# A change to a kernel

A Trainium2 kernel in raw Bass. Each change is traced through the code before it is run; then its result is given, and at the end why.

## The inputs

From the reference program:

~~~python
kernel_name = 'mk_vit_tower_d1_tok_img256_r4_9300f0'
~~~

The reference program's inputs, by name, type and shape:

~~~text
x: float32 [4, 1, 1024, 64]
L0_tok_d_gamma_batched: float32 [1024, 1024]
L0_tok_Wq: float32 [64, 64]
L0_tok_bq: float32 [64]
L0_tok_Wk: float32 [64, 64]
L0_tok_bk: float32 [64]
L0_tok_Wv: float32 [64, 64]
L0_tok_bv: float32 [64]
L0_tok_Wo: float32 [64, 64]
L0_tok_bo: float32 [64]
L0_tok_prelu_a: float32 []
L0_attn_Wx: float32 [64, 128]
L0_attn_bx: float32 [128]
L0_attn_Wbc: float32 [64, 256]
L0_attn_bbc: float32 [256]
L0_attn_Wd: float32 [64, 128]
L0_attn_bd: float32 [128]
L0_attn_Wy: float32 [128, 64]
L0_attn_by: float32 [64]
L0_ffn_gate_w: float32 [64, 16]
L0_ffn_gate_b: float32 [16]
L0_ffn_w1: float32 [16, 64, 128]
L0_ffn_w2: float32 [16, 64, 128]
L0_ffn_w3: float32 [16, 128, 64]
~~~

## The kernel

This version passes the check below. Parts that the changes do not touch are left out, as marked.

~~~python
from contextlib import ExitStack
import concourse.bass as bass
from concourse import mybir
F32 = mybir.dt.float32
BF16 = mybir.dt.bfloat16
I32 = mybir.dt.int32
ALU = mybir.AluOpType
ACT = mybir.ActivationFunctionType
AX_X = mybir.AxisListType.X
PE_ENGINE = mybir.EngineType.PE
SP_ENGINE = mybir.EngineType.SP
P = 128
NB, T, D = 4, 1024, 64
CH = 128
NE, HID = 16, 128
HALVES, UNITS = 2, 4
LAST = UNITS - 1
BH = NB // HALVES
CW = T // 2
JT = T // P
UT = BH * CW // P
TT = UT // BH
STEPS = JT
ALL_STEPS = UNITS * STEPS
DENSE_UNIT = 3
ROUTED_UNITS = (0, 1, 2)
PARTS = len(ROUTED_UNITS)
GB = 4
PAIRS = GB // 2
OWN = NE
OWN_GROUPS = OWN // GB
SHARED = 2 * UT
GROUPS = (OWN + SHARED) // GB
ROUTED = PARTS * GROUPS
def part_of(u):
    return ROUTED_UNITS.index(u)
def part_and_group(n):
    return divmod(n, GROUPS)
SHARED_NO = {n: i for i, n in enumerate(n for n in range(ROUTED) if part_and_group(n)[1] >= OWN_GROUPS)}
SHARED_AT = {i: n for n, i in SHARED_NO.items()}
DENSE = 2 * NE
ALL_GROUPS = ROUTED + DENSE
ALL_PAIRS = ALL_GROUPS // 2
EPS = 1e-5
LAST_TILES = 4
COMBINES = UT // LAST_TILES
D0, X0, B0, C0, SSMCOLS = 0, 128, 256, 384, 512
BK, BQ, BX, BB, BC, BD, PRELU, BO, BY, NVEC = 0, 1, 2, 3, 4, 5, 6, 7, 8, 9
NEG_A, NEG_BO, HALF_BD, NDER = 0, 1, 2, 3
VW, VB, VO, VCOLS = 0, 128, 256, 320
CG = P + 2 * NE
BEAT = {
    "relu": (1, 1), "sq1": (2, 2), "std1": (2, 4), "tanh_table": (6, 4), "turned": (4, 4), "tanh": (14, 6),
    "keep": (15, 11), "half": (21, 21), "sqrt_table": (14, 15), "sq2": (18, 18), "std2": (18, 18), "h": (20, 21),
    "center1": (2, 2), "turn": (5, 6), "d": (7, 7), "x": (8, 8), "b": (10, 12), "c": (12, 14), "out": (15, 16),
    "center2": (16, 17), "turn_h": (21, 19), "count": (24, 21), "owner_row": (28, 14), "prelu": (0, 0),
    "var1": (0, 3), "scale1": (5, 4), "xs": (9, 10), "bx": (11, 12), "scan0": (12, 14), "scan1": (12, 15),
    "read": (13, 15), "residual": (14, 15), "var2": (17, 18), "scale2": (18, 18), "rows2": (18, 1),
    "logits": (19, 18), "mark0": (19, 19), "one0": (22, 19), "mark1": (22, 20), "one1": (22, 21), "place": (26, 24),
    "slots": (26, 24), "spread": (26, 27), "owners": (31, 35), "weights": (24, 22), "dispatch": (4, 22),
}
ROUTING = ("count", "owner_row", "place", "slots", "spread", "owners")
DENSE_WORK = ("dispatch",)
MIX_LAG = 1
MIX_BUFS = 3
PV_LAG = 3
UB = 2 * STEPS
BEATS = UNITS * UB - 2 + PV_LAG + max(last for _, last in BEAT.values()) + 1
FIRST_PROJ_BEAT = 2
PROJ1_BEATS = {5: "V", 7: "K0", 8: "Q0", 9: "K1", 10: "Q1"}
GATE_W_BEAT = 12
SLOT_BUFS = 2
ACT_BUFS = 4
WEIGHTS_AFTER = (-2, -2, -2, -2, 1, 3, 3, 6, 7, 7, 8, 8)
GIVEN_PAIR = 6
FIRST_SPREAD = 8
X_PAIR = 4
FFN_BEAT = 62
FFN_RATES = (4, 4, 0, 1, 1, 0, 2, 1, 1, 0, 2, 0, 1, 0, 1, 0, 0, 0, 1, 2, 1, 2, 4, 0, 3, 0, 1)
POOL_ORDER = ("s0", "s1", "s2", "g0", "g1", "g2")
PIECES = 4
WEIGHT_BUFS = 8
RES_BUFS = 2
SPLIT = 3
LEAD = 2
DENSE_RUNS = (0, 0, 0, 32)
FIRST_TURN = 18
def items():
    order, e = [], 0
    for r, n in enumerate(DENSE_RUNS):
        order += [("dense", k) for k in range(e, e + n)]
        e += n
        if r < PARTS:
            order += [("routed", g) for g in range(r * GROUPS, (r + 1) * GROUPS)]
    return order
ITEMS = items()
ROUTED_POS = [ITEMS.index(("routed", g)) for g in range(ROUTED)]
DENSE_POS = [ITEMS.index(("dense", k)) for k in range(DENSE)]
COMBINE_AFTER = (11, 13, 15, 17, 21, 24)
WARM = 30
def unit_end(u):
    return UB * (u + 1) - 2 + PV_LAG
def due(name, m):
    units = ROUTED_UNITS if name in ROUTING else (DENSE_UNIT,) if name in DENSE_WORK else range(UNITS)
    return [u for u in units if m - unit_end(u) == BEAT[name][u == LAST]]
def scores_at(m):
    step = m // 2 if m % 4 == 2 else (m + 1) // 2
    return [step] if m % 4 in (2, 3) and 0 < step < ALL_STEPS else []
def pv_at(m):
    step = 2 * (m // 4 - 1) + m % 4
    return [step] if m % 4 < 2 and 0 <= step < ALL_STEPS else []
def piece_at(n):
    return n // PIECES - LEAD, n % PIECES
def expert_pieces_at(m):
    k = m - FFN_BEAT
    if not 0 <= k < len(FFN_RATES):
        return []
    first = sum(FFN_RATES[:k])
    return [piece_at(i) for i in range(first, first + FFN_RATES[k])]
def routed_pair(i):
    kind, g = ITEMS[2 * i] if 0 <= i < ALL_PAIRS else ("", 0)
    return g // 2 if kind == "routed" else None
END_AT = tuple(DENSE_POS[(c + 1) * NE - 1] // 2 + 1 for c in range(2))
TURN_AT = (max(END_AT[0] + 1, FIRST_TURN), END_AT[1])
ADD_AT = (TURN_AT[0] + 1, TURN_AT[1])
EARLY_PIECES = sum(len(expert_pieces_at(m)) for m in range(BEATS))
def out_order():
    order = []
    routed = [(u, m) for u in ROUTED_UNITS for m in range(COMBINES)]
    for n in range(ALL_PAIRS + 2):
        order += [part for part, at in zip(routed, COMBINE_AFTER) if at == n]
        if n in ADD_AT:
            order.append((DENSE_UNIT, ADD_AT.index(n)))
    return order
OUT_ORDER = out_order()
def build_layer(nc, xT, dgT, wqk, vecs, wssm, wgate, rows, wvo, wy, w12, w3, out):
    with ExitStack() as ctx:
        def sb(name, shape, dt=F32):
            return ctx.enter_context(nc.sbuf_tensor(name, shape, dt))
        def sem(name):
            return ctx.enter_context(nc.semaphore(name))
        slots_dram = [nc.dram_tensor(f"slots{r}", [GROUPS * GB * P, D], F32).ap() for r in range(PARTS)]
        results_dram = [nc.dram_tensor(f"results{r}", [GROUPS * GB * P, D], F32).ap() for r in range(PARTS)]
        xs = sb("xs", [P, HALVES, T])
        kq = sb("kq", [P, HALVES, 2, T])
        dg = sb("dg", [P, 2, JT, CW])
        v = sb("v", [P, HALVES, JT, BH, D])
        mixed = sb("mixed", [P, MIX_BUFS, BH, CW])
        hT = sb("hT", [P, 2, CW])
        squares = sb("squares", [P, UT, D])
        n1 = sb("n1", [P, UT, D])
        n2 = sb("n2", [P, 2, UT, D])
        nT = sb("nT", [P, CW])
        relu_neg = nT
        stats = sb("stats", [P, 2, 3, UT])
        tnh = sb("tnh", [P, BH, CW])
        keep = sb("keep", [P, BH, CW])
        drive = sb("drive", [P, BH, CW])
        read = tnh
        state = sb("state", [P, BH, 2, CW])
        h = sb("h", [P, UNITS, UT, D])
        wqk_sb = sb("wqk_sb", [P, 2 * P])
        wssm_sb = sb("wssm_sb", [P, SSMCOLS])
        wgate_sb = sb("wgate_sb", [P, 2 * NE])
        cg = sb("cg", [P, CG])
# ... lines 166 to 180 left out
        before = sb("before", [P, P], BF16)
# ... lines 182 to 186 left out
        zeros = sb("zeros", [P, 256])
        logits = sb("logits", [P, UT, NE])
        best = sb("best", [P, 2, UT])
        top = sb("top", [P, 2, UT, NE])
# ... lines 191 to 204 left out
        weight = sb("weight", [P, UNITS, UT, 2])
        slots = sb("slots", [P, SLOT_BUFS, 2 * GB, D])
        slots_t = sb("slots_t", [P, 2, 2 * PAIRS, P])
        silu = sb("silu", [P, 2, 2, PAIRS * P])
# ... lines 209 to 211 left out
        nT2 = sb("nT2", [P, CW])
        dispatch = sb("dispatch", [P, 2, UT, NE])
        pick = xs[:, 0, :].bitcast(BF16).rearrange("p (e m) -> p e m", e=NE)
        spare_xs = xs[:, 1, :].bitcast(BF16)
# ... lines 216 to 220 left out
        ring = ctx.enter_context(nc.psum_tensor("ring", [P, 4, CW], F32))
        acc = ctx.enter_context(nc.psum_tensor("acc", [P, CW], F32))
        side = ctx.enter_context(nc.psum_tensor("side", [P, 2, CW], F32))
        turn = ctx.enter_context(nc.psum_tensor("turn", [P, CW], F32))
# ... lines 225 to 249 left out
        slot_done, owner_done = sem("slot_done"), sem("owner_done")
        spread_done, owner_row = sem("spread_done"), sem("owner_row")
        diff_done, half_done = sem("diff_done"), sem("half_done")
        raw_taken, scale_done = sem("raw_taken"), sem("scale_done")
# ... lines 254 to 269 left out
        def unit_of(u):
            return u // 2, u % 2
        def load_of_dg(th, j):
            return ld_dg[4 * th + j // 2]
        def rows_b(b):
            return slice(b * D, (b + 1) * D)
        def slots_bank(i):
            return ring[:, i, :] if i < 2 else acc[:, :]
        result_bank = turn[:, :]
        sum_bank = side[:, 0, 0:CW // 2]
        x_bank = side[:, 0, :]
        given_bank = side[:, 1, :]
        def spread_bank(e):
            if e % 2 == 1:
                return side[:, 1, :]
            return side[:, 0, :] if e < NE // 2 else acc[:, :]
        def turned_sum(c):
            return side[:, 1, 0:GB * D]
        def cg_tiles():
            return side[:, :, 0:2 * CG].rearrange("p k (t c) -> p k t c", c=CG)
        def count_bank(u):
            return turn[:, 0:(UT + 1) * NE]
        def owner_bank(u):
            return turn[0:1, CW - SHARED:CW]
        def own_expert(block):
            return NE - 1 - block
        def hidden_banks(n):
            return ring[:, 2 * (n % 2):2 * (n % 2) + 2, :]
        def tiles(bank):
            return bank.rearrange("p (i d) -> p i d", d=D)
        KQ_ORDER = ("K0", "Q0", "K1", "Q1")
        def kq_bank(hh, name):
            if hh == 0:
                return side[:, 0 if name[0] == "K" else 1, :]
            return {"K0": turn[:, :], "Q0": side[:, 0, :], "K1": side[:, 1, :], "Q1": turn[:, :]}[name]
        def v_bank(hh, c):
            return (turn[:, :], acc[:, :])[c] if hh == 0 else side[:, c, :]
        def kq_part(hh, name):
            c = int(name[1])
            return kq[:, hh, 0 if name[0] == "K" else 1, c * CW:(c + 1) * CW]
        @block.sync
        def _(sp):
            def load_x(hh, c):
                sp.dma_start(xs[:, hh, c * CW:(c + 1) * CW],
                             xT[hh * BH:(hh + 1) * BH, :, c * CW:(c + 1) * CW].rearrange("b d t -> (b d) t")
                             ).then_inc(ld_x[hh][c], 16)
            def load_dg(th, jj):
                sp.dma_start(dg[:, th, 2 * jj:2 * jj + 2, :],
                             dgT[2 * jj * P:(2 * jj + 2) * P, th * CW:(th + 1) * CW]
                             .rearrange("(a p) t -> p a t", p=P)).then_inc(ld_dg[4 * th + jj], 16)
# ... lines 320 to 340 left out
            def load_slots(i):
                r, g = part_and_group(2 * i)
                if g == 0:
                    sp.wait_ge(scattered[r], 16 * 2 * UT)
                if i >= SLOT_BUFS:
                    sp.wait_ge(sturned, i - SLOT_BUFS + 1)
                sp.dma_start(slots[:, i % SLOT_BUFS, :, :],
                             slots_dram[r][g * GB * P:(g + 2) * GB * P, :]
                             .rearrange("(n p) c -> p n c", p=P)).then_inc(ld_slots[i % SLOT_BUFS], 16)
            def load_weights(k):
                r, g = part_and_group(SHARED_AT[k])
                if g == OWN_GROUPS:
                    sp.wait_ge(owner_done, r + 1)
                _, owner = nc.values_load_multi_w_load_instructions(
                    owner_i[0:1, k * GB:(k + 1) * GB], engines=[SP_ENGINE], min_val=0, max_val=NE - 1,
                    skip_runtime_bounds_check_because="the owner of a block is at most NE - 1")
                if k >= WEIGHT_BUFS:
                    sp.wait_ge(hid_done, ROUTED_POS[SHARED_AT[k - WEIGHT_BUFS]] + 1)
                for j in range(GB):
                    sp.dma_start(w12_shared[rows_b(j % 2), k % WEIGHT_BUFS, j // 2, :],
                                 w12[bass.ds(owner[j] * D, D), :]).then_inc(ld_shared[k % WEIGHT_BUFS], 16)
# ... lines 362 to 369 left out
            def out_tiles(u, i0, n_tiles, b):
                hh, c = unit_of(u)
                t0, nt = c * TT + i0 // BH, n_tiles // BH
                sp.dma_start(
                    out[hh * BH + b, t0 * P:(t0 + nt) * P, :].rearrange("(t p) d -> p t d", p=P),
                    h[:, u, i0:i0 + n_tiles, :].rearrange("p (t b) d -> p t b d", b=BH)[:, :, b, :]).then_inc(out_done, 16)
            done = 0
            for u, m in OUT_ORDER:
                if u == DENSE_UNIT:
                    sp.wait_ge(summed, m + 1)
                else:
                    done += 1
                    sp.wait_ge(combined, done)
# ... lines 383 to 386 left out
        def _(pool):
            n = [0]
            def link(ins):
                n[0] += 1
                ins.then_inc(consts_pool, 1)
                pool.wait_ge(consts_pool, n[0])
# ... lines 393 to 425 left out
            def scatter(u):
                r = part_of(u)
                pool.wait_ge(zeroed, 16 * PARTS)
                pool.wait_ge(norm_done[1], u + 1)
                pool.wait_ge(slot_done, r + 1)
                for i in range(UT):
                    for k in range(2):
                        pool.indirect_dma_start(
                            out=slots_dram[r], out_offset=bass.IndirectOffsetOnAxis(ap=slot_i[:, r, k, i:i + 1], axis=0),
                            in_=n2[:, u % 2, i, :], in_offset=None).then_inc(scattered[r], 16)
            def gather(u):
                r = part_of(u)
                for i in range(RES_BUFS):
                    pool.wait_ge(stored[i], 16 * ((r + 1) * GROUPS // 2 // RES_BUFS))
                for i in range(UT):
                    for k in range(2):
                        pool.indirect_dma_start(
                            out=back_v[:, r, i, k, :], out_offset=None, in_=results_dram[r],
                            in_offset=bass.IndirectOffsetOnAxis(ap=slot_i[:, r, k, i:i + 1], axis=0)
                        ).then_inc(gathered[r * COMBINES + i // LAST_TILES], 16)
            for name in POOL_ORDER:
                u = int(name[1])
                if name[0] == "s":
                    scatter(u)
                else:
                    gather(u)
        @block.scalar
        def _(s):
            def take_kq(hh, name):
                n = 4 * hh + KQ_ORDER.index(name)
                s.wait_ge(kq_proj, n + 1)
                col = BK if name[0] == "K" else BQ
                s.activation(kq_part(hh, name), kq_bank(hh, name), ACT.Identity, bias=vec[:, col:col + 1]).then_inc(kq_done, 1)
            def relus(u):
                s.wait_ge(pv_done, (u + 1) * STEPS)
                if u >= 1:
                    s.wait_ge(c_done, u)
                if u >= 2:
                    s.wait_ge(h2_done, u - 1)
                s.activation(hT[:, u % 2, :], acc[:, :], ACT.Relu, bias=vec[:, BO:BO + 1]).then_inc(relu_done, 1)
                s.activation(relu_neg[:, :], acc[:, :], ACT.Relu, scale=-1.0, bias=der[:, NEG_BO:NEG_BO + 1]).then_inc(relu_done, 1)
            def norm_squares(which, u):
# ... lines 468 to 474 left out
                rows_ = (turn[:, :], n2[:, u % 2].rearrange("p i d -> p (i d)"))[which]
                if u == LAST:
                    s.activation(squares[:, :, :].rearrange("p i d -> p (i d)"), rows_, ACT.Square).then_inc(squared[which], 1)
                    return
                for i in range(UT):
                    last = s.activation(squares[:, i, :], rows_[:, i * D:(i + 1) * D], ACT.Square, accum_out=stats[:, which, 0, i:i + 1])
                last.then_inc(var_done[which], 1)
            def take_raw(u):
                s.wait_ge(cen_done[1], u + 1)
                if u >= 2:
                    s.wait_ge(scattered[part_of(u - 2)], 16 * 2 * UT)
                s.activation(n2[:, u % 2].rearrange("p (k t b) d -> p k t (b d)", k=2, b=BH), cg_tiles()[:, :, :, 0:P],
                             ACT.Copy).then_inc(raw_taken, 1)
            def norm_std(which, u):
                s.wait_ge(var_done[which], u + 1)
                s.activation(stats[:, which, 1, :], stats[:, which, 0, :], ACT.Sqrt, scale=1.0 / D,
                             bias=eps[:, 0:1]).then_inc(std_done[which], 1)
            def scale_rows(u):
                s.wait_ge(scale_done, u + 1)
                s.wait_ge(raw_taken, u + 1)
                for i in range(UT):
                    last = s.activation(n2[:, u % 2, i, :], n2[:, u % 2, i, :], ACT.Copy, scale=stats[:, 1, 2, i:i + 1])
                last.then_inc(norm_done[1], 1)
            def load_table(u, n, func):
                s.activation(spare[:, 4 * u + n:4 * u + n + 1], eps[:, :], func)
            def take_turned(u):
                s.wait_ge(turned, u + 1)
                s.activation(nT[:, :], turn[:, :], ACT.Copy).then_inc(nT_done, 1)
            def take_d(u):
                s.wait_ge(d_done, u + 1)
                if u >= 1:
                    s.wait_ge(wy_done, u)
                    s.wait_ge(scan_done, 2 * u)
                s.activation(tnh[:, :, :], side[:, :, :], ACT.Tanh, scale=0.5, bias=der[:, HALF_BD:HALF_BD + 1]).then_inc(tanh_done, 1)
                s.wait_ge(tanh_done, u + 1)
                s.activation(drive[:, :, :], tnh[:, :, :], ACT.Copy, scale=0.5, bias=0.5).then_inc(sig_done, 1)
            def take_keep(u):
                s.activation(keep[:, :, :], tnh[:, :, :], ACT.Copy, scale=-0.5, bias=0.5).then_inc(keep_done, 1)
            def take_h(u):
                s.wait_ge(h2_done, u + 1)
                s.activation(h[:, u].rearrange("p i d -> p (i d)"), side[:, 1, :], ACT.Copy).then_inc(h_done, 1)
            def take_x(u):
                s.wait_ge(x_turned, 1)
                s.activation(nT2[:, :], x_bank, ACT.Copy).then_inc(nT2_done, 1)
            def take_given():
                s.wait_ge(given_turned, 1)
                s.activation(given_t[:, :], given_bank, ACT.Copy).then_inc(given_done, 1)
            def take_sum(c):
                s.wait_ge(res_done, DENSE_POS[(c + 1) * NE - 1] + 1)
                s.activation(sum_t[:, c, :], sum_bank, ACT.Copy).then_inc(sum_done, 1)
            def half_tanhs(u):
                s.wait_ge(diff_done, u + 1)
                s.activation(half_tanh[:, u], diff[:, u], ACT.Tanh, scale=0.5).then_inc(half_done, 1)
            def take_slots(i):
                s.wait_ge(sturned, i + 1)
                if i >= 2:
                    s.wait_ge(hid_done, ROUTED_POS[2 * (i - 2) + 1] + 1)
                s.activation(slots_t[:, i % 2].rearrange("p n c -> p (n c)"), slots_bank(i), ACT.Copy).then_inc(sin_done, 1)
            def silus(n):
                s.wait_ge(hid_done, n + 1)
                if n >= 2:
                    s.wait_ge(act_done, n - 1)
                s.activation(silu[:, n % 2], hidden_banks(n)[:, :, 0:PAIRS * P], ACT.Silu).then_inc(silu_done, 1)
            def take_result(i):
                s.wait_ge(res_done, ROUTED_POS[2 * i + 1] + 1)
                if i >= RES_BUFS:
                    s.wait_ge(stored[i % RES_BUFS], 16 * (i // RES_BUFS))
                s.activation(res[:, i % RES_BUFS].rearrange("p n d -> p (n d)"), result_bank, ACT.Copy).then_inc(res_read, 1)
                r, g = part_and_group(2 * i)
                s.wait_ge(res_read, i + 1)
                s.dma_start(results_dram[r][g * GB * P:(g + 2) * GB * P, :]
                            .rearrange("(n p) d -> p n d", p=P), res[:, i % RES_BUFS]).then_inc(stored[i % RES_BUFS], 16)
            def expert_piece(i, piece):
                if piece == 0 and routed_pair(i + 1) is not None:
                    take_slots(routed_pair(i + 1))
                if piece in (1, 2) and 0 <= i < ALL_PAIRS:
                    silus(2 * i + piece - 1)
                if piece == 1 and i == X_PAIR:
                    take_x(DENSE_UNIT)
                if piece == 1 and i == GIVEN_PAIR:
                    take_given()
                if piece == 3:
                    if routed_pair(i - 1) is not None:
                        take_result(routed_pair(i - 1))
                    if i in END_AT:
                        take_sum(END_AT.index(i))
# ... lines 561 to 569 left out
            for m in range(BEATS):
# ... lines 571 to 587 left out
                for u in due("rows2", m):
                    if u < LAST:
                        scale_rows(u)
                for u in due("tanh_table", m):
# ... lines 592 to 607 left out
        def _(pe):
            def warm_up(n):
                for i in range(n):
                    pe.matmul(ring[:, 0, 0:P], ones[:, :], ones[:, :], start=True, stop=True)
            def project_kq(hh, name):
# ... lines 613 to 615 left out
                if hh == 0 and c == 1:
                    pe.wait_ge(kq_done, 1 if name == "K1" else 2)
                if hh == 1 and name == "K0":
                    pe.wait_ge(v_done, 1)
# ... lines 620 to 623 left out
                pe.wait_ge(ld_x[hh][c], 16)
                w0 = 0 if name[0] == "K" else P
                pe.matmul(kq_bank(hh, name), wqk_sb[:, w0:w0 + P], xs[:, hh, c * CW:(c + 1) * CW],
                          start=True, stop=True).then_inc(kq_proj, 1)
            def project_v(hh, c):
                pe.wait_ge(wv_done, 2 if c == 0 else 3)
                if hh == 1:
                    pe.wait_ge(kq_done, 4)
                pe.wait_ge(ld_x[hh][c], 16)
                for j in range(JT // 2):
                    x0 = c * CW + j * P
                    mm = pe.matmul(v_bank(hh, c)[:, j * P:(j + 1) * P], xs[:, hh, x0:x0 + P], wv[:, :], start=True, stop=True)
                mm.then_inc(v_proj, 1)
# ... lines 637 to 666 left out
            def center1(u):
                pe.wait_ge(prelu_done, u + 1)
                if u == 0:
                    pe.wait_ge(kq_done, 8)
                else:
                    pe.wait_ge(nT_done, u)
                if u >= 2:
# ... lines 674 to 679 left out
            def turn_norm(u):
                pe.wait_ge(norm_done[0], u + 1)
                rows_ = n1[:, :, :].rearrange("p (t b) d -> p t (b d)", b=BH)
                for t in range(TT):
                    mm = pe.transpose(turn[:, t * P:(t + 1) * P], rows_[:, t, :], ident[:, :])
                mm.then_inc(turned, 1)
            def product(col, done):
                for b in range(BH):
                    mm = pe.matmul(side[:, b, :], wssm_sb[rows_b(b), col:col + CH], nT[rows_b(b), :], start=True, stop=True)
                mm.then_inc(done, 1)
            def product_d(u):
                pe.wait_ge(nT_done, u + 1)
                if u == 0:
                    pe.wait_ge(ld_small, 64)
                    pe.wait_ge(kq_done, 8)
                    pe.wait_ge(gate_w_done, 1)
                else:
                    pe.wait_ge(logits_done, u)
                    pe.wait_ge(h_done, u)
                product(D0, d_done)
            def product_x(u):
                pe.wait_ge(tanh_done, u + 1)
                product(X0, x_done)
            def product_b(u):
                pe.wait_ge(xs_done, u + 1)
                product(B0, b_done)
            def product_c(u):
                pe.wait_ge(bx_done, u + 1)
                product(C0, c_done)
            def ssm_out(u):
                pe.wait_ge(read_done, u + 1)
                for b in range(BH):
                    mm = pe.matmul(side[rows_b(b), 0, :], wy_sb[:, :], read[:, b, :], start=True, stop=True)
                mm.then_inc(wy_done, 1)
            def center2(u):
                pe.wait_ge(hT2_done, u + 1)
                for t in range(TT):
                    mm = pe.matmul(side[:, t // 2, t % 2 * CG:(t % 2 + 1) * CG], hT[:, u % 2, t * P:(t + 1) * P], cg[:, :],
                                   start=True, stop=True)
                mm.then_inc(cen_done[1], 1)
            def turn_h(u):
                pe.wait_ge(raw_taken, u + 1)
                pe.wait_ge(logits_done, u + 1)
                for t in range(TT):
                    mm = pe.transpose(side[:, 1, t * P:(t + 1) * P], hT[:, u % 2, t * P:(t + 1) * P], ident[:, :])
                mm.then_inc(h2_done, 1)
            def count(u):
                r = part_of(u)
                pe.wait_ge(chosen_done, r + 1)
# ... lines 729 to 741 left out
            def owner_rows(u):
                r = part_of(u)
                pe.wait_ge(spread_done, r + 1)
                pe.wait_ge(count_read, r + 1)
                if r == PARTS - 1:
                    pe.wait_ge(*turn_free[0])
                    turn_free[0] = (owner_done, PARTS)
                pe.matmul(owner_bank(u), owner_col[0:SHARED, :], ident[0:SHARED, 0:SHARED],
                          start=True, stop=True).then_inc(owner_row, 1)
            owner = {}
            turn_free = [(nT_done, UNITS)]
            def turn_slots(i):
                if i == 0:
                    pe.wait_ge(mixed_done, ALL_STEPS - 1)
                if i == 2:
                    pe.wait_ge(relu_done, 2 * UNITS)
                pe.wait_ge(ld_slots[i % SLOT_BUFS], 16 * (i // SLOT_BUFS + 1))
                if i >= 3:
                    pe.wait_ge(sin_done, i)
                for q in range(2 * PAIRS):
                    mm = pe.transpose(slots_bank(i)[:, q * P:(q + 1) * P],
                                      slots[:, i % SLOT_BUFS, 2 * q:2 * q + 2, :].rearrange("p n d -> p (n d)"), ident[:, :])
                mm.then_inc(sturned, 1)
            def turn_x(u):
                pe.wait_ge(norm_done[1], u + 1)
                pe.wait_ge(logits_done, u + 1)
                rows_ = n2[:, u % 2].rearrange("p (t b) d -> p t (b d)", b=BH)
                for t in range(TT):
                    mm = pe.transpose(x_bank[:, t * P:(t + 1) * P], rows_[:, t, :], ident[:, :])
                mm.then_inc(x_turned, 1)
            def hidden(p, q):
# ... lines 773 to 790 left out
                for part in range(2):
                    c = (part * PAIRS + q) * P
                    for b in range(2):
                        if g < OWN_GROUPS:
                            w = w12_sb[rows_b(b), own_expert(g * GB + 2 * q + b)]
                        else:
                            w = w12_shared[rows_b(b), k % WEIGHT_BUFS, q]
                        mm = pe.matmul(hidden_banks(p)[:, b, c:c + P], w[:, part * HID:(part + 1) * HID],
# ... lines 799 to 801 left out
            def result(p):
# ... lines 803 to 810 left out
                for k in range(GB):
                    e = own_expert(g * GB + k) if g < OWN_GROUPS else owner[n][k]
                    w = w3_sb[:, e * D:(e + 1) * D] if g < OWN_GROUPS else w3_sb[:, bass.ds(e * D, D)]
                    mm = pe.matmul(result_bank[:, (n % 2 * GB + k) * D:(n % 2 * GB + k + 1) * D], act[:, p % ACT_BUFS, k % 2, k // 2 * P:(k // 2 + 1) * P],
                                   w, start=True, stop=True)
                mm.then_inc(res_done, 1)
            def turn_given():
                pe.wait_ge(dispatch_done, 1)
                pe.wait_ge(h_done, UNITS)
                pe.wait_ge(pick_done, 1)
                for t in range(TT):
                    mm = pe.matmul(given_bank[:, t * P:(t + 1) * P], pieces[:, t].rearrange("p b c -> p (b c)"), ident_b[:, :],
                                   start=True, stop=True)
                mm.then_inc(given_turned, 1)
            def spread_gate(e):
                pe.wait_ge(given_done, 1)
                pe.wait_ge(nT2_done, 1)
                if e >= 2:
                    pe.wait_ge(weighed_done, e - 1)
                if e == NE // 2:
                    pe.wait_ge(sin_done, ROUTED // 2)
                pe.matmul(spread_bank(e), pick[:, e, :], given_t[:, :], start=True, stop=True).then_inc(spread_out, 1)
            def hidden_dense(p):
                c, e = divmod(ITEMS[p][1], NE)
                if c == 0:
                    pe.wait_ge(weighed_done, e + 1)
                pe.wait_ge(act_done, p - 1)
                cols = slice(c * PAIRS * P, (c + 1) * PAIRS * P)
                for part in range(2):
                    for b in range(BH):
                        x = weighed[rows_b(b), e, cols] if part else nT2[rows_b(b), cols]
                        mm = pe.matmul(hidden_banks(p)[:, b, part * PAIRS * P:(part + 1) * PAIRS * P],
                                       w12_sb[rows_b(b), e, part * HID:(part + 1) * HID], x, start=True, stop=True)
                mm.then_inc(hid_done, 1)
            def result_dense(p):
                c, e = divmod(ITEMS[p][1], NE)
                if c == 0 and e == 0:
                    pe.wait_ge(weighed_done, NE // 2)
                if c == 1 and e == 0:
                    pe.wait_ge(sum_done, 1)
                pe.wait_ge(act_done, p + 1)
                for b in range(BH):
                    mm = pe.matmul(sum_bank[rows_b(b), :], w3_sb[:, e * D:(e + 1) * D], act[:, p % ACT_BUFS, b, :],
                                   start=e == 0, stop=e == NE - 1)
                mm.then_inc(res_done, 1)
            def turn_sum(c):
                pe.wait_ge(sum_done, c + 1)
                if c == 1:
                    pe.wait_ge(summed, 1)
                for t in range(PAIRS):
                    mm = pe.transpose(turned_sum(c)[:, t * P:(t + 1) * P], sum_t[:, c, t * P:(t + 1) * P], ident[:, :])
                mm.then_inc(sum_turned, 1)
            def expert_piece(i, piece):
                if piece in (0, 1) and 0 <= i < ALL_PAIRS:
                    p = 2 * i + piece
                    if ITEMS[p][0] == "routed":
                        for q in range(PAIRS):
                            hidden(p, q)
                    else:
                        hidden_dense(p)
                if piece == 0 and i == X_PAIR:
                    turn_x(DENSE_UNIT)
                if piece == 0 and i == GIVEN_PAIR:
                    turn_given()
                if piece in (0, 1) and 0 <= 2 * (i - FIRST_SPREAD) < NE:
                    spread_gate(2 * (i - FIRST_SPREAD) + piece)
                if piece == 2 and 1 <= i <= ALL_PAIRS:
                    for p in (2 * i - 2, 2 * i - 1):
                        (result if ITEMS[p][0] == "routed" else result_dense)(p)
                if piece == 3:
                    if routed_pair(i + 2) is not None:
                        turn_slots(routed_pair(i + 2))
                    if i in TURN_AT:
                        turn_sum(TURN_AT.index(i))
# ... lines 885 to 893 left out
            for m in range(BEATS):
# ... lines 895 to 903 left out
                if m in PROJ1_BEATS:
                    if PROJ1_BEATS[m] == "V":
                        project_v(1, 0)
                        project_v(1, 1)
                    else:
                        project_kq(1, PROJ1_BEATS[m])
                if m == GATE_W_BEAT:
                    pe.wait_ge(ld_small, 64)
                    pe.wait_ge(kq_done, 6)
                    pe.matmul(side[:, 0, 0:2 * NE], center_m[:, :], wgate_sb[:, :], start=True, stop=True).then_inc(cg_done, 1)
                for u in due("count", m):
                    count(u)
                for u in due("owner_row", m):
                    owner_rows(u)
                for u in due("center2", m):
                    center2(u)
                for u in due("turn_h", m):
                    turn_h(u)
                for u in due("center1", m):
                    center1(u)
# ... lines 924 to 940 left out
        def _(dve):
            steps = [0]
            def link(ins):
                steps[0] += 1
                ins.then_inc(dve_step, 1)
                dve.wait_ge(dve_step, steps[0])
            def row_of(r, n):
                return r[:, :].unsqueeze(1).broadcast_to([P, n, r.shape[1]])
            def take_v(hh, c):
                dve.wait_ge(v_proj, 2 * hh + c + 1)
                dve.tensor_tensor(v[:, hh, c * JT // 2:(c + 1) * JT // 2].rearrange("p j b d -> p (j b) d"),
                                  tiles(v_bank(hh, c)), row_of(row_v, JT), ALU.add).then_inc(v_done, 1)
            def mix(step):
                u, j = divmod(step, STEPS)
                if u < 2 and j % 2 == 0:
                    dve.wait_ge(load_of_dg(u, j), 16)
                dve.wait_ge(scores_done, step + 1)
                if step >= MIX_BUFS:
                    dve.wait_ge(pv_done, step - MIX_BUFS + 1)
                r = 2 * (step % 2)
                dve.tensor_tensor(mixed[:, step % MIX_BUFS], ring[:, r:r + 2, :],
                                  dg[:, u % 2, j, :].unsqueeze(1).broadcast_to([P, BH, CW]), ALU.mult).then_inc(mixed_done, 1)
            def prelu(u):
                dve.wait_ge(relu_done, 2 * u + 2)
                dve.scalar_tensor_tensor(out=hT[:, u % 2, :], in0=relu_neg[:, :], scalar=der[:, NEG_A:NEG_A + 1],
                                         in1=hT[:, u % 2, :], op0=ALU.mult, op1=ALU.add).then_inc(prelu_done, 1)
            def norm_var(which, u):
                dve.wait_ge(squared[which], 1)
                dve.tensor_reduce(stats[:, which, 0, :], squares[:, :, :], AX_X, ALU.add).then_inc(var_done[which], 1)
            def norm_scale(which, u):
                dve.wait_ge(std_done[which], u + 1)
                if which == 1:
                    if u >= 1:
                        dve.wait_ge(norm_done[1], u)
                    dve.reciprocal(stats[:, 1, 2, :], stats[:, 1, 1, :]).then_inc(scale_done, 1)
                    if u == LAST:
                        dve.wait_ge(scale_done, u + 1)
                        dve.wait_ge(raw_taken, u + 1)
# ... lines 979 to 986 left out
            def ssm_xs(u):
                dve.wait_ge(x_done, u + 1)
                dve.wait_ge(sig_done, u + 1)
                dve.scalar_tensor_tensor(out=drive[:, :, :], in0=side[:, :, :], scalar=vec[:, BX:BX + 1], in1=drive[:, :, :],
                                         op0=ALU.add, op1=ALU.mult).then_inc(xs_done, 1)
            def ssm_bx(u):
                dve.wait_ge(b_done, u + 1)
                dve.wait_ge(xs_done, u + 1)
                dve.scalar_tensor_tensor(out=drive[:, :, :], in0=side[:, :, :], scalar=vec[:, BB:BB + 1], in1=drive[:, :, :],
                                         op0=ALU.add, op1=ALU.mult).then_inc(bx_done, 1)
            def ssm_scan(u, b):
                dve.wait_ge(bx_done, u + 1)
                dve.wait_ge(keep_done, u + 1)
                if u >= 2:
                    dve.wait_ge(read_done, u - 1)
                start = 0.0 if u % 2 == 0 else state[:, b, 0, CW - 1:CW]
                dve.tensor_tensor_scan(state[:, b, u % 2, :], keep[:, b, :], drive[:, b, :], start,
                                       ALU.mult, ALU.add).then_inc(scan_done, 1)
            def ssm_read(u):
                dve.wait_ge(c_done, u + 1)
                dve.wait_ge(scan_done, 2 * u + 2)
                dve.scalar_tensor_tensor(out=read[:, :, :], in0=side[:, :, :], scalar=vec[:, BC:BC + 1],
                                         in1=state[:, :, u % 2, :], op0=ALU.add, op1=ALU.mult).then_inc(read_done, 1)
            def residual(u):
                dve.wait_ge(wy_done, u + 1)
                dve.scalar_tensor_tensor(out=hT[:, u % 2, :], in0=side[:, 0, :], scalar=vec[:, BY:BY + 1], in1=hT[:, u % 2, :],
                                         op0=ALU.add, op1=ALU.add).then_inc(hT2_done, 1)
            def take_logits(u):
                dve.wait_ge(cen_done[1], u + 1)
                dve.wait_ge(scale_done, u + 1)
                for k in range(2):
                    i = slice(k * UT // 2, (k + 1) * UT // 2)
                    raw = cg_tiles()[:, k, :, P:CG].rearrange("p t (b e) -> p t b e", b=BH)
                    scale = stats[:, 1, 2, i].rearrange("p (t b) -> p t b", b=BH).unsqueeze(3).broadcast_to([P, UT // 4, BH, NE])
                    link(dve.tensor_tensor(logits[:, i, :].rearrange("p (t b) e -> p t b e", b=BH), raw, scale, ALU.mult))
                dve.tensor_tensor(logits[:, :, :], logits[:, :, :], row_of(row, UT), ALU.add).then_inc(logits_done, 1)
            full = [P, UT, NE]
            def choose_marks(u, k):
                if k == 0:
                    dve.wait_ge(logits_done, u + 1)
                link(dve.tensor_reduce(best[:, k], logits[:, :, :], AX_X, ALU.max))
                link(dve.tensor_tensor(mark[:, :, :], logits[:, :, :], best[:, k].unsqueeze(2).broadcast_to(full), ALU.is_equal))
                link(dve.tensor_tensor(mark[:, :, :], mark[:, :, :], rank_of[:, :].unsqueeze(1).broadcast_to(full), ALU.mult))
            def choose_one(u, k):
                link(dve.tensor_reduce(r_b[:, k], mark[:, :, :], AX_X, ALU.max))
                link(dve.tensor_tensor(top[:, k], mark[:, :, :], r_b[:, k].unsqueeze(2).broadcast_to(full), ALU.is_equal))
                if k == 0:
                    link(dve.scalar_tensor_tensor(out=logits[:, :, :], in0=top[:, 0], scalar=-3e38, in1=logits[:, :, :],
                                                  op0=ALU.mult, op1=ALU.add))
                    return
                if u != DENSE_UNIT:
                    if part_of(u) >= 1:
                        dve.wait_ge(count_done, part_of(u))
                    dve.tensor_tensor(chosen[:, 0:UT, :], top[:, 0], top[:, 1], ALU.add).then_inc(chosen_done, 1)
                dve.tensor_tensor(diff[:, u], best[:, 0], best[:, 1], ALU.subtract).then_inc(diff_done, 1)
            def place(u):
                n = UT * NE
                dve.wait_ge(count_done, part_of(u) + 1)
                ranks = count_bank(u)[:, 0:n].rearrange("p (i e) -> p i e", e=NE)
                link(dve.tensor_scalar(n_int[:, :], count_bank(u)[:, n:n + NE], 1.0, float(P - 1), ALU.max, ALU.add))
                link(dve.tensor_scalar(n_int[:, :], n_int[:, :], -P, None, ALU.bitwise_and))
                link(dve.tensor_tensor_scan(first_slot[:, 1:NE], ones16[:, 1:NE], n_int[:, 0:NE - 1], 0.0, ALU.mult, ALU.add))
                link(dve.scalar_tensor_tensor(out=slot[:, :, :], in0=ranks, scalar=float(P),
                                              in1=first_slot[:, :].unsqueeze(1).broadcast_to(full), op0=ALU.is_ge, op1=ALU.mult))
                dve.scalar_tensor_tensor(out=slot[:, :, :], in0=ranks, scalar=-float(P), in1=slot[:, :, :],
                                         op0=ALU.add, op1=ALU.add).then_inc(count_read, 1)
            def give_slots(u):
                r = part_of(u)
                dve.wait_ge(count_read, r + 1)
                link(dve.tensor_tensor(found[:, :, :, :], top[:, :, :, :],
                                       slot[:, :, :].unsqueeze(1).broadcast_to([P, 2, UT, NE]), ALU.mult))
                link(dve.tensor_reduce(slot_f[:, :, :], found[:, :, :, :], AX_X, ALU.add))
                dve.scalar_tensor_tensor(out=slot_i[:, r], in0=r_b[:, :, :], scalar=float(P), in1=slot_f[:, :, :],
                                         op0=ALU.mult, op1=ALU.add).then_inc(slot_done, 1)
            def spread(u):
                r = part_of(u)
                link(dve.tensor_tensor(is_past[:, :], first_slot[0:SHARED, :], block_at[:, :], ALU.is_le))
                if r >= 1:
                    dve.wait_ge(owner_row, r)
                dve.tensor_reduce(owner_col[:, :], is_past[:, :], AX_X, ALU.add).then_inc(spread_done, 1)
            def owners(u):
                r = part_of(u)
                dve.wait_ge(owner_row, r + 1)
                of_part = owner_i[:, r * SHARED:(r + 1) * SHARED]
                link(dve.tensor_scalar(of_part, owner_bank(u), -1.0, None, ALU.add))
                dve.tensor_scalar(of_part, of_part, NE - 1, None, ALU.bitwise_and).then_inc(owner_done, 1)
            def weights(u):
                dve.wait_ge(half_done, u + 1)
                for k in range(2):
                    link(dve.tensor_scalar(weight[:, u, :, k], half_tanh[:, u], 0.5 - k, 0.5, ALU.mult, ALU.add))
            def gated(n):
                dve.wait_ge(silu_done, n + 1)
                if n >= ACT_BUFS:
                    dve.wait_ge(res_done, n - ACT_BUFS + 1)
                dve.tensor_tensor(act[:, n % ACT_BUFS], hidden_banks(n)[:, :, PAIRS * P:2 * PAIRS * P], silu[:, n % 2],
                                  ALU.mult).then_inc(act_done, 1)
            def dispatches(u):
                for k in range(2):
                    link(dve.tensor_tensor(dispatch[:, k], top[:, k], weight[:, u, :, k].unsqueeze(2).broadcast_to(full), ALU.mult))
                link(dve.tensor_tensor(dispatch[:, 0], dispatch[:, 0], dispatch[:, 1], ALU.add))
                dve.wait_ge(pieces_zeroed, 1)
                rest, left = (dispatch[:, k].rearrange("p (t b) e -> p t b e", b=BH) for k in range(2))
                high, mid, low = (pieces[:, :, :, n:SPLIT * NE:SPLIT] for n in range(SPLIT))
                link(dve.tensor_copy(high, rest))
                link(dve.tensor_tensor(left, rest, high, ALU.subtract))
                link(dve.tensor_copy(mid, left))
                dve.tensor_tensor(low, left, mid, ALU.subtract).then_inc(dispatch_done, 1)
            def weigh(e):
                dve.wait_ge(spread_out, e + 1)
                dve.wait_ge(mixed_done, ALL_STEPS)
                dve.wait_ge(nT2_done, 1)
                dve.tensor_tensor(weighed[:, e, :], spread_bank(e), nT2[:, :], ALU.mult).then_inc(weighed_done, 1)
            def add_sum(c):
                i = slice(c * GB, (c + 1) * GB)
                dve.wait_ge(sum_turned, c + 1)
                dve.wait_ge(h_done, DENSE_UNIT + 1)
                dve.tensor_tensor(h[:, DENSE_UNIT, i], h[:, DENSE_UNIT, i], tiles(turned_sum(c)), ALU.add).then_inc(summed, 1)
            def expert_piece(i, piece):
                if piece in (0, 1) and 0 <= 2 * (i - FIRST_SPREAD) < NE:
                    weigh(2 * (i - FIRST_SPREAD) + piece)
                if piece in (2, 3) and 0 <= i < ALL_PAIRS:
                    gated(2 * i + piece - 2)
                if piece == 1:
                    for c, at in enumerate(COMBINE_AFTER):
                        if at == i:
                            combine(*divmod(c, COMBINES))
                if piece == 3 and i in ADD_AT:
                    add_sum(ADD_AT.index(i))
            def combine(r, m):
                u = ROUTED_UNITS[r]
                i = slice(m * LAST_TILES, (m + 1) * LAST_TILES)
                dve.wait_ge(gathered[r * COMBINES + m], 16 * 2 * LAST_TILES)
                dve.wait_ge(h_done, u + 1)
                got = back_v[:, r, i]
                link(dve.tensor_tensor(got, got, weight[:, u, i, :].unsqueeze(3).broadcast_to([P, LAST_TILES, 2, D]), ALU.mult))
                link(dve.tensor_tensor(h[:, u, i], h[:, u, i], got[:, :, 0, :], ALU.add))
                dve.tensor_tensor(h[:, u, i], h[:, u, i], got[:, :, 1, :], ALU.add).then_inc(combined, 1)
            dve.wait_ge(ld_vec, 16)
            link(dve.tensor_scalar(der[:, NEG_A:NEG_BO + 1], vec[:, PRELU:BO + 1], -1.0, None, ALU.mult))
            dve.tensor_scalar(der[:, HALF_BD:HALF_BD + 1], vec[:, BD:BD + 1], 0.5, None, ALU.mult).then_inc(der_done, 1)
            dve.wait_ge(der_done, 1)
            dve.wait_ge(wvo_done, 1)
            dve.wait_ge(consts_pool, 3)
            dve.tensor_copy(wv[0:D, 0:D], acc[0:D, 0:D]).then_inc(wv_done, 1)
            dve.tensor_copy(wv[D:P, D:P], acc[D:P, 0:D]).then_inc(wv_done, 1)
            dve.tensor_copy(row_v[:, :], acc[:, D:2 * D]).then_inc(wv_done, 1)
            dve.wait_ge(wv_done, 3)
            take_v(0, 0)
            dve.wait_ge(consts, 1)
            for m in range(BEATS):
                if m >= MIX_LAG and (m - MIX_LAG) % 2 == 0 and m - MIX_LAG < 2 * ALL_STEPS:
                    mix((m - MIX_LAG) // 2)
                if m == FIRST_PROJ_BEAT:
                    take_v(0, 1)
                if m in PROJ1_BEATS and PROJ1_BEATS[m] == "V":
                    take_v(1, 0)
                    take_v(1, 1)
                if m == GATE_W_BEAT:
                    dve.wait_ge(cg_done, 1)
                    dve.tensor_copy(gate_w[:, :], side[:, 0, 0:2 * NE]).then_inc(gate_w_done, 1)
                for u in due("place", m):
                    place(u)
                for u in due("slots", m):
                    give_slots(u)
                for u in due("spread", m):
                    spread(u)
                for u in due("owners", m):
                    owners(u)
                for u in due("weights", m):
                    weights(u)
                for u in due("dispatch", m):
                    dispatches(u)
                if LAST in due("var2", m):
                    norm_var(1, LAST)
                for u in due("scale2", m):
                    norm_scale(1, u)
                for u in due("logits", m):
                    take_logits(u)
                for k in range(2):
                    for u in due(f"mark{k}", m):
                        choose_marks(u, k)
                    for u in due(f"one{k}", m):
                        choose_one(u, k)
                for u in due("prelu", m):
                    prelu(u)
                if LAST in due("var1", m):
                    norm_var(0, LAST)
                for u in due("scale1", m):
                    norm_scale(0, u)
                for u in due("xs", m):
                    ssm_xs(u)
                for u in due("bx", m):
                    ssm_bx(u)
                for b in range(BH):
                    for u in due(f"scan{b}", m):
                        ssm_scan(u, b)
                for u in due("read", m):
                    ssm_read(u)
                for u in due("residual", m):
                    residual(u)
                for n, piece in expert_pieces_at(m):
                    expert_piece(n, piece)
            for piece_no in range(EARLY_PIECES, (LEAD + ALL_PAIRS + 2) * PIECES):
                expert_piece(*piece_at(piece_no))
def kernel(**inputs):
    import numpy as np
    import concourse.bacc as bacc
    from concourse.bass_utils import run_bass_kernel_spmd as run
    def a(name):
        return np.asarray(inputs[name])
    def both(m):
        return np.concatenate([m, m], axis=0)
    def diagonal(m):
        z = np.zeros_like(m)
        return np.concatenate([np.concatenate([m, z], axis=1), np.concatenate([z, m], axis=1)], axis=0)
    wbc, bbc = a("L0_attn_Wbc"), a("L0_attn_bbc")
    n = wbc.shape[1] // 2
    wqk = np.concatenate([diagonal(a("L0_tok_Wk")), diagonal(a("L0_tok_Wq"))], axis=1)
    wssm = both(np.concatenate([a("L0_attn_Wd"), a("L0_attn_Wx"), wbc[:, :n], wbc[:, n:]], axis=1))
    vecs = np.stack([both(a("L0_tok_bk")), both(a("L0_tok_bq")), a("L0_attn_bx"), bbc[:n], bbc[n:], a("L0_attn_bd"),
                     np.broadcast_to(a("L0_tok_prelu_a"), (P,)), both(a("L0_tok_bo")), both(a("L0_attn_by"))], axis=1)
    wv_t = a("L0_tok_Wv").T
    wvo = np.concatenate([wv_t, wv_t, np.broadcast_to(a("L0_tok_bv")[:, None], (D, P)), a("L0_tok_Wo")], axis=1)
    w12 = np.concatenate([a("L0_ffn_w1"), a("L0_ffn_w2")], axis=2).reshape(NE * D, 2 * HID)
    arrays = {
        "xT": a("x").reshape(NB, T, D).transpose(0, 2, 1),
        "dgT": a("L0_tok_d_gamma_batched").T,
        "wqk": wqk, "vecs": vecs, "wssm": wssm, "wgate": diagonal(a("L0_ffn_gate_w")),
        "rows": np.broadcast_to(a("L0_ffn_gate_b"), (P, NE)),
        "wvo": wvo, "wy": a("L0_attn_Wy"), "w12": w12,
        "w3": a("L0_ffn_w3").transpose(1, 0, 2).reshape(HID, -1),
    }
    arrays = {k: np.ascontiguousarray(m) for k, m in arrays.items()}
    nc = bacc.Bacc("TRN2", target_bir_lowering=False, num_devices=1)
    args = [nc.dram_tensor(k, m.shape, mybir.dt.from_np(m.dtype), kind="ExternalInput").ap() for k, m in arrays.items()]
    out = nc.dram_tensor("out", (NB, T, D), F32, kind="ExternalOutput").ap()
    build_layer(nc, *args, out)
    r = run(nc, [arrays], core_ids=[0])
    return r.results[0]["out"]
~~~

## The check

Each version is built for the chip and then run in the instruction-level simulator with its race detector on. The run must end, and the outputs must be finite and agree with the reference within bounds. A version can fail by a data race, a semaphore race, a deadlock, NaN or inf, wrong values, a read of memory that it has not written, or a refusal by the build. The simulator fills memory that was never written with NaN and refuses most reads of bytes that still belong to an earlier tile. The race detector takes semaphore waits and drains, with what follows from them, as order. Queue order serves between TensorE's matmuls and transposes, except in the row-tile case below; on another engine it does not order a compute instruction's write after an earlier compute instruction's read, whatever the distance. It also counts as data races, when nothing orders them, two engines on one PSUM bank and 32-partition quadrant, reads included; two matmuls from different row tiles of one tiling mode into one bank and quadrant; and two Pool instructions in which different Q7 cores both read or both write the same 16 partitions, the cores being counted from each operand's start partition. A wait on an engine's compute instruction covers its earlier compute instructions. Most reads of SBUF or PSUM bytes last written under another tensor's name are refused, padding included.

## Change 1, to the kernel above

~~~diff
--- before.py
+++ after.py
@@ -53,11 +53,11 @@
     "relu": (1, 1), "sq1": (2, 2), "std1": (2, 4), "tanh_table": (6, 4), "turned": (4, 4), "tanh": (14, 6),
     "keep": (15, 11), "half": (21, 21), "sqrt_table": (14, 15), "sq2": (18, 18), "std2": (18, 18), "h": (20, 21),
     "center1": (2, 2), "turn": (5, 6), "d": (7, 7), "x": (8, 8), "b": (10, 12), "c": (12, 14), "out": (15, 16),
-    "center2": (16, 17), "turn_h": (21, 19), "count": (24, 21), "owner_row": (28, 14), "prelu": (0, 0),
+    "center2": (16, 17), "turn_h": (21, 19), "count": (24, 24), "owner_row": (30, 28), "prelu": (0, 0),
     "var1": (0, 3), "scale1": (5, 4), "xs": (9, 10), "bx": (11, 12), "scan0": (12, 14), "scan1": (12, 15),
     "read": (13, 15), "residual": (14, 15), "var2": (17, 18), "scale2": (18, 18), "rows2": (18, 1),
-    "logits": (19, 18), "mark0": (19, 19), "one0": (22, 19), "mark1": (22, 20), "one1": (22, 21), "place": (26, 24),
-    "slots": (26, 24), "spread": (26, 27), "owners": (31, 35), "weights": (24, 22), "dispatch": (4, 22),
+    "logits": (19, 18), "mark0": (19, 19), "one0": (22, 19), "mark1": (22, 20), "one1": (22, 21), "place": (27, 26),
+    "slots": (28, 26), "spread": (28, 26), "owners": (33, 31), "weights": (24, 22), "dispatch": (4, 22),
 }
 ROUTING = ("count", "owner_row", "place", "slots", "spread", "owners")
 DENSE_WORK = ("dispatch",)
@@ -102,7 +102,8 @@
     return UB * (u + 1) - 2 + PV_LAG
 def due(name, m):
     units = ROUTED_UNITS if name in ROUTING else (DENSE_UNIT,) if name in DENSE_WORK else range(UNITS)
-    return [u for u in units if m - unit_end(u) == BEAT[name][u == LAST]]
+    last = ROUTED_UNITS[-1] if name in ROUTING else LAST
+    return [u for u in units if m - unit_end(u) == BEAT[name][u == last]]
 def scores_at(m):
     step = m // 2 if m % 4 == 2 else (m + 1) // 2
     return [step] if m % 4 in (2, 3) and 0 < step < ALL_STEPS else []
@@ -1144,12 +1145,6 @@
                 if m == GATE_W_BEAT:
                     dve.wait_ge(cg_done, 1)
                     dve.tensor_copy(gate_w[:, :], side[:, 0, 0:2 * NE]).then_inc(gate_w_done, 1)
-                for u in due("place", m):
-                    place(u)
-                for u in due("slots", m):
-                    give_slots(u)
-                for u in due("spread", m):
-                    spread(u)
                 for u in due("owners", m):
                     owners(u)
                 for u in due("weights", m):
@@ -1184,6 +1179,12 @@
                     ssm_read(u)
                 for u in due("residual", m):
                     residual(u)
+                for u in due("place", m):
+                    place(u)
+                for u in due("slots", m):
+                    give_slots(u)
+                for u in due("spread", m):
+                    spread(u)
                 for n, piece in expert_pieces_at(m):
                     expert_piece(n, piece)
             for piece_no in range(EARLY_PIECES, (LEAD + ALL_PAIRS + 2) * PIECES):
~~~

### Trace

1. The diff in order.
 - BEAT hunk: moves `count`, `owner_row`, `place`, `slots`, `spread`, `owners`. These touch PSUM `turn`, the DVE buffers `first_slot`, `slot`, `owner_col`, `owner_i`, and semaphores `count_read`, `slot_done`, `spread_done`, `owner_row`, `owner_done`.
 - `due` hunk: the second value now applies to unit 2 for routing names.
 - Two DVE hunks: `place`, `give_slots`, `spread` move from before `owners` to after `residual`. No wait is removed.

2. Beats. `unit_end(u)` is 16u+17, giving 17, 33, 49, 65. Beats for units 0, 1, 2:

| name | old | new |
|---|---|---|
| count | 41, 57, 73 | 41, 57, 73 |
| place | 43, 59, 75 | 44, 60, 75 |
| slots | 43, 59, 75 | 45, 61, 75 |
| spread | 43, 59, 75 | 45, 61, 75 |
| owner_row | 45, 61, 77 | 47, 63, 77 |
| owners | 48, 64, 80 | 50, 66, 80 |

 Unit 2 keeps its beats; units 0 and 1 slip by 1 or 2, except `count`, which stays.

3. Does the shorter loop lose work? `max(last)` falls from 35 to 31, so BEATS is 64-2+3+31+1 = 97, formerly 101. The latest due beat among the printed entries is `dispatch` at 65+22 = 87, and the last early piece is at 62+26 = 88. `EARLY_PIECES` stays 32. Nothing is dropped.

4. Are the scratch tiles still intact when read? `give_slots(0)` at 45 reads `top` and `r_b`; `choose_one(1,0)` rewrites them at 55. For unit 1 the beats are 61 against 71, and for unit 2, 75 against 84. `slot` passes through `dve.wait_ge(count_read, r + 1)`. `first_slot` is finished under a `link` before `spread`, whose read is also a `link`. Later links wait on the same engine, covering the unlinked tail reads before the next `place`. `owner_col` is guarded by `dve.wait_ge(owner_row, r)`. These close.

5. Does anything overwrite `turn` between count and its readers? `count(0)` at 41 follows `turn_norm(1)` at 38; `owner_rows(0)` at 47 has `pe.wait_ge(count_read, r + 1)`; `center1(2)` is at 51. Formerly owners(0) at 48 preceded prelu(2) at 49, so `pe.wait_ge(prelu_done, u + 1)` also covered the owner read. Now owners(0) at 50 follows prelu(2), and that implied order is gone. `center1` has a further `if u >= 2:` whose body is left out. Its condition matches the first unit that has an earlier routed part to protect, but its content cannot be quoted. No printed line shows a conflict.

6. Is there a cycle around beat 45? `spread(0)` now stands after `ssm_scan(1, b)`, which waits `keep_done` 2, a scalar instruction at beat 48. Scalar's tanh(1) at 47 needs `d_done` from PE beat 40 and `scan_done` 2. PE stops at 47 for `spread_done`, after all of these; `product_c(1)` is at 45. `residual(1)` at DVE 47 waits for PE 48, but spread is already issued at 45. Then owners(0) at 50 follows prelu(2), whose relus need pv step 23 at PE 49. PE reaches 51 only afterwards. No cycle.

7. Unit 1 overlaps the experts. `turn_slots(0)` at PE 62 waits `mixed_done` 31, meaning mix(30), which opens DVE beat 61 ahead of scan and spread. It also needs scatter 0, so `slot_done` 1 from 45. Scalar's `take_slots(0)` at 63 then lets keep(2) at 64 run, freeing scan and spread at 61; PE passes `owner_rows(1)` at 63. owners(1) at DVE 66 now follows prelu(3) at 65, which needs pv step 31 at PE 65. `turn_slots(2)` is at PE 68 and `center1(3)` at 67, both later. `load_weights(4)` waits `owner_done` 2; DVE 63's residual already needed PE 64 before owners, so delaying it to 66 adds only the relu chain.

8. Beat 75: ssm_xs(3) now precedes place(2). It waits `x_done` from PE 73 and `sig_done`, after PE 72. PE needs `spread_done` 3 only at 77. result's turn use is at 72, then 80, with the Python order of count, owner and result unchanged. This closes as well.

9. `take_raw(3)` waits scattered[1], which depends on slots at 61; scalar meets it much later. Operands and instructions are unchanged, so legality is unaffected.

10. No printed line fails. The riskiest access is the delayed owner read of `turn` against `center1`, resting on the unseen guard under `if u >= 2:`. For count against owner row, `pe.wait_ge(count_read, r + 1)` closes it. The forecast is a pass.

Verdict before the run: it passes the check (chance of passing: 88 in 100).

### Result

The version passed the check. It also gave the right result on a Trainium2 chip.

## Why change 1 passed

A near version deadlocked:

~~~text
DeadlockException: Deadlock detected!
simulate(): machine quiescent with 9 timeline(s) still parked — deadlock:
  Core 0: PE waits for DVE, DVE waits for PE.
  Core 0: PE is stuck at I-2038 (EventSemaphore, just before kernel.py:815): owner_done (Sem175) is 2 and must be >= 3. DVE I-3608 (TensorScalarPtr, kernel.py:1073) would add 1, but comes 2 instructions after I-3604, where DVE is stuck.
  Core 0: DVE is stuck at I-3604 (TensorScalarPtr, kernel.py:1013): wy_done (Sem166) is 3 and must be >= 4. PE I-2050 (Matmult, kernel.py:713) would add 1, but comes 10 instructions after I-2038, where PE is stuck.
[cut]
~~~

From that version to this one:

~~~diff
--- before.py
+++ after.py
@@ -1146,4 +1146,6 @@
                     dve.wait_ge(cg_done, 1)
                     dve.tensor_copy(gate_w[:, :], side[:, 0, 0:2 * NE]).then_inc(gate_w_done, 1)
+                for u in due("owners", m):
+                    owners(u)
                 for u in due("weights", m):
                     weights(u)
@@ -1184,6 +1186,4 @@
                 for u in due("spread", m):
                     spread(u)
-                for u in due("owners", m):
-                    owners(u)
                 for n, piece in expert_pieces_at(m):
                     expert_piece(n, piece)
~~~

The tightest place is beat 80, where `owners` for unit 2 (49+31) and `residual` for unit 3 (65+15) fall together on DVE. `residual(3)` waits `wy_done` 4, which PE's `ssm_out(3)` gives only at beat 81 (65+16). PE has an earlier need. `owner_rows(2)` sets `turn_free[0] = (owner_done, PARTS)`, and piece 18, `expert_piece(2, 2)`, which runs `result` for items 2 and 3 (pair 1), falls at beat 80 and uses `turn`. The wait inside `result` is left out, but the message shows PE held at `owner_done` 3 there.

This version moves `place`, `give_slots` and `spread` after `residual` and leaves `owners(u)` ahead of `for u in due("weights", m):`. So `owners(2)` issues before DVE can park at `residual(3)`. Its own input, `owner_row` 3, comes from PE beat 77, fed by `spread(2)` at DVE beat 75.

The near version put `owners` after `residual` too. Its message closes the circle: DVE at I-3604 needs `wy_done` 4 from PE I-2050, PE at I-2038 needs `owner_done` 3 from DVE I-3608, and each producer is queued behind the other stall. The deciding rule is from the code and message: a queue's later increment cannot be reached past its own blocked wait.

The trace in hindsight. The forecast was right. Recounted: the beat table, 97 against 101 beats, 87 and 88 as last beats, 32 early pieces, and `result` on `turn` at 72 then 80 all hold.

Steps 6 and 8 decided it for spread and place, but neither tested the beat that mattered. Step 8 names `result` at 80 and stops short of `owners(2)` against `residual(3)` in that same beat, so the line that prevents the near version's deadlock goes unnamed.

Step 5, and step 10 after it, rest on a left-out body under `if u >= 2:` in `center1`. The pass shows no race reported there in this run; which line guards it remains unprinted.

To carry over. When work on one engine is moved past a blocking wait within the same beat, list every semaphore the moved or neighbouring work increments and check whether the engine that feeds the wait needs one of them earlier in its own queue.
